# Transformer block: causal linear attention with routed and shared experts

A Trainium2 kernel in raw Bass, and a series of changes to it. Each change is traced through the code, then its result is given.

The kernel normalizes 2048 rows, runs causal linear attention in eight units (four groups of 512 rows, two halves of the features), adds the projection to the input, and then adds top-2 routed experts and a shared expert. Matrix operands are split into a high part, by the Scalar engine, and a low part, by GpSimd or the Vector engine, and three products replace one. The sync queue loads weights into raw buffers that share memory with `e_raw`, `xg` and slots of `work`, and reloads a buffer when the counts of `e_hi_s` and `e_lo_s` say it has been split. Each compute engine runs its own loop over the units, and counted semaphores such as `o_hi`, `o_lo`, `num_s` and `proj_ready` order the engines. Routing runs on the Vector engine between units and builds its one-hot tables in `xg` and `hot_mem`.

## The inputs

The reference program's inputs, by name, type and shape:

~~~text
L0_attn_x: float32 [4, 512, 256]
L0_attn_W_qkv: float32 [768, 256]
L0_attn_W_out: float32 [256, 256]
L0_ffn_w_router: float32 [256, 8]
L0_ffn_w_gate: float32 [8, 256, 176]
L0_ffn_w_up: float32 [8, 256, 176]
L0_ffn_w_down: float32 [8, 176, 256]
L0_ffn_ws_gate: float32 [256, 352]
L0_ffn_ws_up: float32 [256, 352]
L0_ffn_ws_down: float32 [352, 256]
~~~

## The kernel

This version passes the check below. Parts that the changes do not touch are left out, as marked.

~~~python
from contextlib import ExitStack
import concourse.bass as bass
from concourse import mybir
F32 = mybir.dt.float32
F32R = mybir.dt.float32r
F16 = mybir.dt.float16
I32 = mybir.dt.int32
ALU = mybir.AluOpType
ACT = mybir.ActivationFunctionType
AX = mybir.AxisListType.X
EARLY = 3
P = 128
T = 2048
D = 256
KD = D // P
NT = T // P
GT = 512
NG = T // GT
TG = GT // P
E = 8
F = 176
FH = F // 2
FS = 352
SCH = [(0, 128), (128, 128), (256, 96)]
NS = 39
SCALE = 2.5
HD_SCALE = 0.25
EPS_LN = 1e-5
EPS_ATT = 1e-9
C_ID, C_TRI, C_DESC, C_RESET, C_THR, C_I40, C_I128, C_TOK, C_END = (
    0, 128, 256, 264, 392, 408, 448, 576, 608)
W_OUT = KD * 3 * D
W_SDN = KD * 2 * FS
W_COLS = W_SDN + 3 * D
EG = KD * 2 * F
ED = 2 * D
B_K, B_V, B_Q, B_PROJ, B_ROUTE = 0, 1, 2, 6, 7
L_OFF, R_OFF, T_OFF, TAB_OFF = 0, 128, 256, 384
W_EQ, W_EK, W_RQ, W_RK, W_NUM, W_P, W_KC, W_KVC, W_SLOTS = range(0, 18, 2)
UNITS = 2 * NG
CHUNKS = 3 * NG
WD = (0, W_OUT, W_OUT + KD * D)
WS = (0, W_SDN, W_SDN + 2 * D, W_COLS)
WS_ROWS = (P, P, SCH[2][1])
def wait_if(eng, s, n):
    if not (isinstance(n, int) and n <= 0):
        eng.wait_ge(s, n)
def proj_bank(n):
    return B_ROUTE if n in (5, 7) else B_PROJ
def build(nc, x, consts, wr, wqkv, wout, wsgu, wsdn_a, wsdn_b, egu, edn, out):
    xn_dram = nc.dram_tensor("xn_rows", (T, D), F32).ap()
    y_dram = nc.dram_tensor("y_rows", (NS * P, D), F32).ap()
    with ExitStack() as ctx:
        def sb(name, shape, dt):
            return ctx.enter_context(nc.sbuf_tensor(name, shape, dt))
        def sem(name):
            return ctx.enter_context(nc.semaphore(name))
        ps = ctx.enter_context(nc.psum_tensor("ps", [P, 8, 512], F32))
# ... lines 59 to 70 left out
        e_raw = sb("e_raw", [P, EG + ED], F32)
        t_hi = sb("t_hi", [P, 4, GT], F32R)
        t_lo = sb("t_lo", [P, 4, GT], F32R)
        work = sb("work", [P, W_SLOTS, GT], F32)
        xg = sb("xg", [P, 4, D], F32)
        cst = sb("cst", [P, C_END], F32)
        ones = sb("ones", [P, P], F32)
        stats = sb("stats", [P, TG, 6], F32)
        mv = sb("mv", [P, NT, 2], F32)
        std = sb("std", [P, NT], F32)
        rz = sb("rz", [P, NT, E], F32)
        rp = sb("rp", [P, NT, E], F32)
        rc = sb("rc", [P, NT, E], F32)
        m1 = sb("m1", [P, NT, E], F32)
        m2 = sb("m2", [P, NT, E], F32)
        small = sb("small", [P, 8, NT], F32)
        wgt = sb("wgt", [P, 2, NT], F32)
        pm_i = sb("pm_i", [P, 2 * NT], I32)
        eps_col = sb("eps_col", [P, 1], F32)
        slot = sb("slot", [P, 2 * NT], F32)
        slot_i = sb("slot_i", [P, 2 * NT], I32)
        pm = sb("pm", [P, 2 * NT], F16)
        jm = sb("jm", [P, 2 * NT], F16)
        hot_mem = sb("hot_mem", [P, 2 * NT * NS], F16)
        tok_i = sb("tok_i", [P, NS], I32)
        etab_f = sb("etab_f", [1, NS], F32)
        etab = sb("etab", [1, NS + 2], I32)
        x_in = [sem(f"x_in{g}") for g in range(NG)]
        cst_in, wr_in, wd_in, ws_in = (sem(n) for n in ("cst_in", "wr_in", "wd_in", "ws_in"))
        e_in = [sem(f"e_in{e}") for e in range(E)]
        xn_out, acc_out = sem("xn_out"), sem("acc_out")
        stat_s, var_ready, std_ready, rstd_ready, xn_ready = (
            sem(n) for n in ("stat_s", "var_ready", "std_ready", "rstd_ready", "xn_ready"))
        tr_ready, xT_hi_ready, xT_lo_ready, logits_ready = (
            sem(n) for n in ("tr_ready", "xT_hi_ready", "xT_lo_ready", "logits_ready"))
        ones_ready, wr_hi_s, wr_lo_s = sem("ones_ready"), sem("wr_hi_s"), sem("wr_lo_s")
        wd_hi_s, wd_lo_s, ws_hi_s, ws_lo_s, e_hi_s, e_lo_s = (
            sem(n) for n in ("wd_hi_s", "wd_lo_s", "ws_hi_s", "ws_lo_s", "e_hi_s", "e_lo_s"))
        k_ready, v_ready, q_ready, k_act, q_act = (
            sem(n) for n in ("k_ready", "v_ready", "q_ready", "k_act", "q_act"))
        phik_s, kv_s, kc_s, kvc_s, phiq_s = (sem(n) for n in ("phik_s", "kv_s", "kc_s", "kvc_s", "phiq_s"))
        den_s, num_s, ln_s, rec_s, out_s, o_hi, o_lo = (
            sem(n) for n in ("den_s", "num_s", "ln_s", "rec_s", "out_s", "o_hi", "o_lo"))
        proj_ready, acc_done = sem("proj_ready"), sem("acc_done")
        rt, z_ready, ez_ready, mask_ready, prefix_ready = (
            sem(n) for n in ("rt", "z_ready", "ez_ready", "mask_ready", "prefix_ready"))
        hot_ready, hot_used, tab_ready, tok_ready, etab_ready, slots_ready = (
            sem(n) for n in ("hot_ready", "hot_used", "tab_ready", "tok_ready", "etab_ready", "slots_ready"))
        gathered = [sem(f"gathered{b}") for b in range(4)]
        xt_ready, xt_hi_s, xt_lo_s, gu_ready, silu_s, h_s = (
            sem(n) for n in ("xt_ready", "xt_hi_s", "xt_lo_s", "gu_ready", "silu_s", "h_s"))
        ht_ready, ht_hi_s, ht_lo_s, y_ready, y_copied = (
            sem(n) for n in ("ht_ready", "ht_hi_s", "ht_lo_s", "y_ready", "y_copied"))
        y_stored = [sem(f"y_stored{b}") for b in range(2)]
        g_ready, u_ready, s_silu, s_h, s_hi, s_lo, down_ready = (
            sem(n) for n in ("g_ready", "u_ready", "s_silu", "s_h", "s_hi", "s_lo", "down_ready"))
        y_in = [sem(f"y_in{b}") for b in range(4)]
        add1, add2, fin_s = sem("add1"), sem("add2"), sem("fin_s")
        lg_ready, lg_copied = sem("lg_ready"), sem("lg_copied")
        def flat(i, n=1):
            return work[:, i:i + n, :].rearrange("p a b -> p (a b)")
        ws_raw = flat(0, 5)[:, 0:W_COLS]
        xn_rows = flat(W_KC, 4).rearrange("p (i d) -> p i d", d=D)
        hotj = hot_mem[:].rearrange("p (i n) -> p i n", n=NS)
        before_hot = hot_mem[:].bitcast(F32)
        tot = before_hot[:, 0:E * NT].rearrange("p (e t) -> p e t", e=E)
        etab_w = before_hot[0:1, E * NT:E * (NT + NS)].rearrange("p (j e) -> p j e", e=E)
        def raw_expert(e):
            if e % 2 == 0 or e == E - 1:
                return e_raw[:, 0:EG], e_raw[0:FH, EG:EG + ED]
            return xg[:].rearrange("p b d -> p (b d)")[:, 0:EG], work[0:FH, W_EQ + 1, :]
        wd_raw = flat(W_NUM, 4)
        lg = work[0:E, W_RQ + 1:W_RK + 2:2, :]
        s_buf = work[:, W_KC, 0:2 * F].rearrange("p (b f) -> p b f", b=2)
        h_buf = work[:, W_KC + 1, 0:2 * F].rearrange("p (b f) -> p b f", b=2)
        y_buf = work[:, W_P, :].rearrange("p (b f) -> p b f", b=2)
        def xt(t, b):
            return t[:, 0, b * D:(b + 1) * D]
        def ht(t, b):
            return t[0:FH, 1, b * D:(b + 1) * D]
        yg = flat(W_KVC, 2).rearrange("p (b d) -> p b d", b=4)
        def s_ring(t, i):
            if i % 6 < 4:
                return t[:, i % 6, :]
            e = (eg_hi, eg_lo)[t is t_lo]
            return e[:, (i % 6 - 4) * GT:(i % 6 - 3) * GT]
        block = ctx.enter_context(nc.Block())
        @block.sync
        def _(sp):
            xv = x.rearrange("(t p) d -> p t d", p=P)
            ov = out.rearrange("(t p) d -> p t d", p=P)
            nv = xn_dram.rearrange("(t p) d -> p t d", p=P)
            yv = y_dram.rearrange("(t p) d -> p t d", p=P)
            sp.dma_start(x_acc[:, 0:TG, :], xv[:, 0:TG, :]).then_inc(x_in[0], 16)
            sp.dma_start(cst[:], consts).then_inc(cst_in, 16)
            sp.dma_start(wr_raw[:], wr).then_inc(wr_in, 16)
            for g in range(1, NG):
                sp.dma_start(x_acc[:, g * TG:(g + 1) * TG, :],
                             xv[:, g * TG:(g + 1) * TG, :]).then_inc(x_in[g], 16)
            sp.dma_start(wd_raw[:, 0:W_OUT], wqkv).then_inc(wd_in, 16)
            sp.dma_start(wd_raw[:, W_OUT:W_OUT + KD * D], wout).then_inc(wd_in, 16)
            def expert(e):
                if e >= 2:
                    before = e - 2 if e < E - 1 else e - 1
                    sp.wait_ge(e_hi_s, 2 * before + 2)
                    sp.wait_ge(e_lo_s, 2 * before + 2)
                g, d = raw_expert(e)
                sp.dma_start(g, egu[:, e, :]).then_inc(e_in[e], 16)
                sp.dma_start(d, edn[:, e, :]).then_inc(e_in[e], 16)
            expert(0)
            expert(1)
            for g in range(NG):
                sp.wait_ge(xn_ready, TG * (g + 1))
                sp.dma_start(nv[:, g * TG:(g + 1) * TG, :],
                             xn_rows[:, TG * (g % 2):TG * (g % 2 + 1), :]).then_inc(xn_out, 16)
                if g < NG - 1:
                    sp.wait_ge(xn_out, 16 * (g + 1))
            for e in range(2, E):
                expert(e)
            sp.wait_ge(o_lo, 2 * NG)
            sp.dma_start(ws_raw[:, 0:W_SDN], wsgu).then_inc(ws_in, 16)
            sp.dma_start(ws_raw[:, W_SDN:W_SDN + 2 * D], wsdn_a).then_inc(ws_in, 16)
            sp.dma_start(ws_raw[0:SCH[2][1], W_SDN + 2 * D:W_COLS], wsdn_b).then_inc(ws_in, 16)
            with sp.Fori(0, NS // 2) as j:
                for b in range(2):
                    sp.wait_ge(y_copied, j * 2 + (b + 1))
                    sp.dma_start(yv[:, bass.ds(j * 2 + b, 1), :],
                                 y_buf[:, b:b + 1, :]).then_inc(y_stored[b], 16)
            sp.wait_ge(y_copied, NS)
            sp.dma_start(yv[:, NS - 1:NS, :], y_buf[:, 0:1, :]).then_inc(y_stored[0], 16)
            for g in range(NG):
                for h in range(2):
                    sp.wait_ge(fin_s, 2 * g + h + 1)
                    a = TG * g + 2 * h
                    sp.dma_start(ov[:, a:a + 2, :], x_acc[:, a:a + 2, :]).then_inc(acc_out, 16)
            sp.wait_ge(acc_out, 16 * 2 * NG)
            sp.wait_ge(xn_out, 16 * NG)
        @block.gpsimd
        def _(pool):
            q = nc.gpsimd
            q.memset(ones[:], 1.0).then_inc(ones_ready, 1)
            q.memset(eps_col[:], EPS_ATT).then_inc(ones_ready, 1)
            def low(dst, raw, high, done):
                q.tensor_tensor(dst, raw, high.bitcast(F32), ALU.subtract).then_inc(done, 1)
            q.memset(etab[:], 0).then_inc(ones_ready, 1)
            pool.wait_ge(wr_hi_s, 1)
            low(wr_lo[:], wr_raw[:], wr_hi[:], wr_lo_s)
            def expert_low(u):
                pool.wait_ge(e_hi_s, 2 * u + 2)
                g, d = slice(u * EG, (u + 1) * EG), slice(u * ED, (u + 1) * ED)
                raw_g, raw_d = raw_expert(u)
                low(eg_lo[:, g], raw_g, eg_hi[:, g], e_lo_s)
                low(ed_lo[:, d], raw_d, ed_hi[:, d], e_lo_s)
            def gather(t):
                q.indirect_dma_start(
                    out=xg[:, t % 4, :], out_offset=None, in_=xn_dram,
                    in_offset=bass.IndirectOffsetOnAxis(ap=tok_i[:, t:t + 1], axis=0),
                ).then_inc(gathered[t % 4], 16)
            for h in range(2):
                pool.wait_ge(wd_hi_s, h + 1)
                low(w_lo[:, WD[h]:WD[h + 1]], wd_raw[:, WD[h]:WD[h + 1]], w_hi[:, WD[h]:WD[h + 1]], wd_lo_s)
            for e in range(EARLY):
                expert_low(e)
            def out_low(u):
                pool.wait_ge(o_hi, u + 1)
                low(t_lo[:, u % 4, :], work[:, W_NUM + u % 2, :], t_hi[:, u % 4, :], o_lo)
            for u in range(UNITS):
                c = u % 2
                if u >= 2:
                    out_low(u - 2)
                pool.wait_ge(phiq_s, u + 1)
                pool.wait_ge(kc_s, u + 1)
                if u >= 2:
                    pool.wait_ge(out_s, u - 1)
                q.tensor_tensor(work[:, W_P + c, :], work[:, W_RQ + c, :], work[:, W_KC + c, :],
                                ALU.mult).then_inc(den_s, 1)
                pool.wait_ge(kvc_s, u + 1)
                if u >= 2:
                    pool.wait_ge(o_lo, u - 1)
                q.tensor_tensor(work[:, W_NUM + c, :], work[:, W_RQ + c, :], work[:, W_KVC + c, :],
                                ALU.mult).then_inc(num_s, 1)
                if u + EARLY < E:
                    expert_low(u + EARLY)
                if u == UNITS - 2:
                    pool.wait_ge(tok_ready, 1)
                    pool.wait_ge(xn_out, 16 * NG)
                    for t in range(4):
                        gather(t)
            out_low(UNITS - 2)
            def shared_low(h):
                n = WS_ROWS[h]
                pool.wait_ge(ws_hi_s, h + 1)
                low(w_lo[0:n, WS[h]:WS[h + 1]], ws_raw[0:n, WS[h]:WS[h + 1]], w_hi[0:n, WS[h]:WS[h + 1]], ws_lo_s)
            for t in range(4, NS):
                pool.wait_ge(xt_ready, t - 3)
                gather(t)
                if 8 <= t < 11:
                    shared_low(t - 8)
            for b in range(2):
                pool.wait_ge(y_stored[b], 16 * ((NS + 1 - b) // 2))
            for i in range(NT):
# ... lines 272 to 280 left out
        def _(act):
            a = nc.scalar
            def high(dst, raw, done):
                a.activation(dst, raw, ACT.Copy).then_inc(done, 1)
            def sqrt(g):
                act.wait_ge(var_ready, g + 1)
                a.activation(std[:, g * TG:(g + 1) * TG], mv[:, g * TG:(g + 1) * TG, 1],
                             ACT.Sqrt).then_inc(std_ready, 1)
            def xT_high(g):
                for k in range(KD):
                    act.wait_ge(tr_ready, 2 * g + k + 1)
                    high(xT_hi[:, k, g * GT:(g + 1) * GT], ps[:, 3 + (2 * g + k) % 3, :], xT_hi_ready)
            def logits_copy(g):
                act.wait_ge(lg_ready, g + 1)
                if g >= 2:
                    act.wait_ge(logits_ready, g - 1)
                a.activation(lg[:, g % 2, :], ps[0:E, B_PROJ, :], ACT.Copy).then_inc(lg_copied, 1)
            def expert_high(e):
                g, d = slice(e * EG, (e + 1) * EG), slice(e * ED, (e + 1) * ED)
                act.wait_ge(e_in[e], 32)
                raw_g, raw_d = raw_expert(e)
                high(eg_hi[:, g], raw_g, e_hi_s)
                high(ed_hi[:, d], raw_d, e_hi_s)
            def dense_high(h):
                high(w_hi[:, WD[h]:WD[h + 1]], wd_raw[:, WD[h]:WD[h + 1]], wd_hi_s)
# ... lines 306 to 323 left out
            def k_parts(u):
                c, b = u % 2, 3 * (u % 2)
                act.wait_ge(k_ready, u + 1)
                if u >= 2:
                    act.wait_ge(kvc_s, u - 1)
                a.activation(work[:, W_EK + c, :], ps[:, b + B_K, :], ACT.Exp)
                a.activation(work[:, W_RK + c, :], ps[:, b + B_K, :], ACT.Relu).then_inc(k_act, 1)
            def q_parts(u):
                c, b = u % 2, 3 * (u % 2)
                act.wait_ge(q_ready, u + 1)
                if u >= 1:
                    act.wait_ge(phiq_s, u)
                if u >= 2:
                    act.wait_ge(num_s, u - 1)
                a.activation(work[:, W_EQ, :], ps[:, b + B_Q, :], ACT.Exp)
                a.activation(work[:, W_RQ + c, :], ps[:, b + B_Q, :], ACT.Relu).then_inc(q_act, 1)
            def reciprocal(u):
                d = work[:, W_P + u % 2, :]
                act.wait_ge(den_s, u + 1)
                a.activation(d, d, ACT.Ln, bias=eps_col[:, 0:1]).then_inc(ln_s, 1)
                act.wait_ge(ln_s, u + 1)
                a.activation(d, d, ACT.Exp, scale=-1.0).then_inc(rec_s, 1)
            def out_high(u):
                act.wait_ge(out_s, u + 1)
                if u >= 4:
                    act.wait_ge(proj_ready, 2 * ((u - 4) // 2 + 1))
                high(t_hi[:, u % 4, :], work[:, W_NUM + u % 2, :], o_hi)
            a.preload_act_table_set("natural_log_exp_and_others")
            act.wait_ge(ones_ready, 3)
            k_parts(0)
            q_parts(0)
            logits_copy(3)
            expert_high(2)
            for u in range(UNITS + 1):
                if 1 <= u < UNITS:
                    k_parts(u)
                if u >= 2:
                    out_high(u - 2)
                if 1 <= u < UNITS:
                    q_parts(u)
                if u == 0:
                    act.wait_ge(z_ready, 1)
                    a.activation(rz[:], rz[:], ACT.Exp).then_inc(ez_ready, 1)
                if 1 <= u:
                    reciprocal(u - 1)
                if u + EARLY < E:
                    expert_high(u + EARLY)
            def shared_high():
                act.wait_ge(proj_ready, 2 * NG)
                act.wait_ge(ws_in, 48)
                for h in range(3):
                    n = WS_ROWS[h]
                    high(w_hi[0:n, WS[h]:WS[h + 1]], ws_raw[0:n, WS[h]:WS[h + 1]], ws_hi_s)
            def h_high(t, b):
                act.wait_ge(ht_ready, t + 1)
                wait_if(act, y_ready, t - 1)
                high(ht(t_hi, b), ps[0:FH, 4 + b, 0:D], ht_hi_s)
            def x_high(t, b):
                act.wait_ge(xt_ready, t + 1)
                wait_if(act, gu_ready, t - 1)
                high(xt(t_hi, b), ps[:, b, 0:D], xt_hi_s)
            def silu(t, b):
                act.wait_ge(gu_ready, t + 1)
                wait_if(act, h_s, t - 1)
                a.activation(s_buf[:, b, :], ps[:, 2 + b, 0:F], ACT.Silu).then_inc(silu_s, 1)
            def y_copy(t, b, stored):
                act.wait_ge(y_ready, t + 1)
                wait_if(act, y_stored[b], stored)
                a.activation(y_buf[:, b, :], ps[:, 6 + b, 0:D], ACT.Copy).then_inc(y_copied, 1)
            def r_step(j, b, first=False, behind=True, ahead=True):
                t = j * 2 + b
                if ahead:
                    x_high(t + 1, 1 - b)
                silu(t, b)
                if not first:
                    h_high(t - 1, 1 - b)
                if behind:
                    y_copy(t - 2, b, (j - 1) * 16)
# ... lines 402 to 414 left out
            def s_high(i):
                n = SCH[i % 3][1]
                act.wait_ge(s_h, i + 1)
                if i < 6:
                    act.wait_ge(y_ready, NS)
                else:
                    act.wait_ge(down_ready, 2 * ((i - 6) // 3 + 1))
                high(s_ring(t_hi, i)[0:n], work[0:n, 2 + i % 2, :], s_hi)
            act.wait_ge(ws_lo_s, 3)
            for i in range(CHUNKS):
                n = SCH[i % 3][1]
                act.wait_ge(g_ready, i + 1)
                if i >= 2:
                    act.wait_ge(s_h, i - 1)
                a.activation(work[0:n, i % 2, :], ps[0:n, 2 * (i % 2), :], ACT.Silu).then_inc(s_silu, 1)
                if i == 0:
                    y_copy(NS - 1, 0, 16 * (NS // 2))
# ... lines 432 to 435 left out
        def _(dve):
            v = nc.vector
            def low(dst, full, high, done):
                v.tensor_tensor(dst, full, high.bitcast(F32), ALU.subtract).then_inc(done, 1)
            def row_stats(g):
# ... lines 441 to 451 left out
            def normed(g):
# ... lines 453 to 459 left out
                for i in range(g * TG, (g + 1) * TG):
                    v.tensor_scalar(xn_rows[:, i % 8, :], x_acc[:, i, :], mv[:, i, 0:1], std[:, i:i + 1],
                                    ALU.subtract, ALU.mult).then_inc(xn_ready, 1)
            def xT_low(g):
                for k in range(KD):
                    dve.wait_ge(xT_hi_ready, 2 * g + k + 1)
                    cols = slice(g * GT, (g + 1) * GT)
                    low(xT_lo[:, k, cols], ps[:, 3 + (2 * g + k) % 3, :], xT_hi[:, k, cols], xT_lo_ready)
# ... lines 468 to 480 left out
            def link(ins):
                n_rt[0] += 1
                ins.then_inc(rt, 1)
                dve.wait_ge(rt, n_rt[0])
            def over_e(ap):
                return ap.unsqueeze(2).broadcast_to([P, NT, E])
# ... lines 487 to 489 left out
            def route_logits():
                dve.wait_ge(logits_ready, NG)
                link(v.tensor_reduce(mx, logits, AX, ALU.max))
                v.tensor_tensor(rz[:], logits, over_e(mx), ALU.subtract).then_inc(z_ready, 1)
            def first_max(mask, top):
                link(v.tensor_reduce(top, rp[:], AX, ALU.max))
                link(v.tensor_tensor(rc[:], rp[:], over_e(top), ALU.is_equal))
                link(v.tensor_tensor(rc[:], rc[:], desc, ALU.mult))
                link(v.tensor_reduce(c1, rc[:], AX, ALU.max))
                link(v.tensor_tensor(mask, rc[:], over_e(c1), ALU.is_equal))
            def route_top2():
                dve.wait_ge(ez_ready, 1)
                link(v.tensor_reduce(sm, rz[:], AX, ALU.add))
                link(v.reciprocal(sm, sm))
                link(v.tensor_tensor(rp[:], rz[:], over_e(sm), ALU.mult))
                dve.wait_ge(cst_in, 16)
                first_max(m1[:], p1)
                link(v.scalar_tensor_tensor(out=rp[:], in0=m1[:], scalar=-2.0, in1=rp[:],
                                            op0=ALU.mult, op1=ALU.add))
                first_max(m2[:], p2)
                v.tensor_tensor(rz[:], m1[:], m2[:], ALU.add).then_inc(mask_ready, 1)
                link(v.tensor_tensor(ws, p1, p2, ALU.add))
                link(v.reciprocal(ws, ws))
                for k, pk in enumerate((p1, p2)):
                    link(v.scalar_tensor_tensor(out=wgt[:, k, :], in0=pk, scalar=SCALE, in1=ws,
                                                op0=ALU.mult, op1=ALU.mult))
            def route_slots():
# ... lines 517 to 528 left out
                link(v.tensor_tensor(small[:, 7, 0:E], small[:, 6, E:2 * E], small[:, 6, 0:E], ALU.subtract))
                link(v.tensor_scalar(small[:, 7, 0:E], small[:, 7, 0:E], float(P), None, ALU.mult))
                link(v.tensor_tensor(rp[:].rearrange("p t e -> p (t e)"), rp[:].rearrange("p t e -> p (t e)"),
                                     rc[:].rearrange("p t e -> p (t e)"), ALU.subtract))
                link(v.tensor_tensor(cum, cum, small[:, 7, 0:E].unsqueeze(2).broadcast_to([P, E, NT]), ALU.add))
                before = ps[:, B_ROUTE, R_OFF:R_OFF + NT * E].rearrange("p (t e) -> p t e", e=E)
                link(v.tensor_tensor(rc[:], before, cum.rearrange("p e t -> p t e"), ALU.add))
                for k, m in enumerate((m1, m2)):
                    link(v.tensor_tensor(m[:], m[:], rc[:], ALU.mult))
                    link(v.tensor_reduce(slot[:, k * NT:(k + 1) * NT], m[:], AX, ALU.add))
                v.tensor_copy(slot_i[:], slot[:]).then_inc(slots_ready, 1)
                dve.wait_ge(slots_ready, 1)
                link(v.tensor_scalar(pm_i[:], slot_i[:], P - 1, None, ALU.bitwise_and))
                link(v.tensor_copy(pm[:], pm_i[:]))
                link(v.tensor_tensor(jm[:], slot[:], pm[:], ALU.subtract))
                link(v.tensor_scalar(jm[:], jm[:], 1.0 / P, None, ALU.mult))
                j40 = cst[0:1, C_I40:C_I40 + NS].unsqueeze(2).broadcast_to([1, NS, E])
                ends = small[0:1, 6, E:2 * E].unsqueeze(1).broadcast_to([1, NS, E])
                link(v.tensor_tensor(etab_w[:], j40, ends, ALU.is_ge))
                link(v.tensor_reduce(etab_f[:], etab_w[:], AX, ALU.add))
                v.tensor_scalar(etab[:, 2:NS + 2], etab_f[:], float(E - 1), None, ALU.min).then_inc(etab_ready, 1)
            hotp = xg[:].rearrange("p b d -> p (b d)").bitcast(F16).rearrange("p (i s) -> p i s", s=P)
            def route_hot(k):
                if k == 0:
                    dve.wait_ge(e_lo_s, 2 * (E - 2))
                    i40 = cst[:, C_I40:C_I40 + NS].unsqueeze(1).broadcast_to([P, 2 * NT, NS])
                    link(v.tensor_tensor(hotj[:], jm[:].unsqueeze(2).broadcast_to([P, 2 * NT, NS]), i40, ALU.is_equal))
                    tok = cst[:, C_TOK:C_TOK + 2 * NT].unsqueeze(2).broadcast_to([P, 2 * NT, NS])
                    link(v.tensor_tensor(hotj[:], hotj[:], tok, ALU.mult))
                else:
                    dve.wait_ge(hot_used, 1)
                i128 = cst[:, C_I128:C_I128 + P].unsqueeze(1).broadcast_to([P, NT, P])
                v.tensor_tensor(hotp, pm[:, k * NT:(k + 1) * NT].unsqueeze(2).broadcast_to([P, NT, P]), i128,
                                ALU.is_equal).then_inc(hot_ready, 1)
            def route_table():
                dve.wait_ge(hot_used, 2)
                v.tensor_copy(tok_i[:], ps[:, B_ROUTE, TAB_OFF:TAB_OFF + NS]).then_inc(tok_ready, 1)
            def keys(u):
                c, b = u % 2, 3 * (u % 2)
                ek, rk = work[:, W_EK + c, :], work[:, W_RK + c, :]
                kc, kvc = work[:, W_KC + c, :], work[:, W_KVC + c, :]
                dve.wait_ge(k_act, u + 1)
                v.scalar_tensor_tensor(out=rk, in0=ek, scalar=1.0, in1=rk, op0=ALU.min,
                                       op1=ALU.add).then_inc(phik_s, 1)
                dve.wait_ge(phik_s, u + 1)
                dve.wait_ge(v_ready, u + 1)
                v.tensor_tensor(ek, rk, ps[:, b + B_V, :], ALU.mult).then_inc(kv_s, 1)
                if u >= 2:
                    dve.wait_ge(den_s, u - 1)
                else:
                    dve.wait_ge(xn_out, 16 * NG)
                one = ones[:, 0:1].broadcast_to([P, GT])
                v.tensor_tensor_scan(kc, one, rk, 0.0, ALU.mult,
                                     ALU.add).then_inc(kc_s, 1)
                dve.wait_ge(kv_s, u + 1)
                if u >= 2:
                    dve.wait_ge(num_s, u - 1)
                v.tensor_tensor_scan(kvc, one, ek, 0.0, ALU.mult,
                                     ALU.add).then_inc(kvc_s, 1)
            def queries(u):
                c = u % 2
                rq = work[:, W_RQ + c, :]
                dve.wait_ge(q_act, u + 1)
                v.scalar_tensor_tensor(out=rq, in0=work[:, W_EQ, :], scalar=1.0, in1=rq, op0=ALU.min,
                                       op1=ALU.add).then_inc(phiq_s, 1)
            def divided(u):
                n = work[:, W_NUM + u % 2, :]
                dve.wait_ge(rec_s, u + 1)
                dve.wait_ge(num_s, u + 1)
                v.tensor_tensor(n, n, work[:, W_P + u % 2, :], ALU.mult).then_inc(out_s, 1)
            def out_low(u):
                dve.wait_ge(o_hi, u + 1)
                low(t_lo[:, u % 4, :], work[:, W_NUM + u % 2, :], t_hi[:, u % 4, :], o_lo)
            def add_proj(n):
                dve.wait_ge(proj_ready, n + 1)
                two = x_acc[:, 2 * n:2 * n + 2, :].rearrange("p a b -> p (a b)")
                v.scalar_tensor_tensor(out=two, in0=ps[:, proj_bank(n), :], scalar=HD_SCALE, in1=two, op0=ALU.mult,
                                       op1=ALU.add).then_inc(acc_done, 1)
            dve.wait_ge(ones_ready, 3)
            keys(0)
            queries(0)
            route_logits()
            for u in range(UNITS + 2):
                if 1 <= u < UNITS:
                    keys(u)
                if u >= 4:
                    add_proj(u - 4)
                if 1 <= u < UNITS:
                    queries(u)
                if 1 <= u <= UNITS:
                    divided(u - 1)
                if u == 0:
                    route_top2()
                if u == 2:
                    route_slots()
                if u == 3:
                    route_hot(0)
                if u == 4:
                    route_hot(1)
                if u == 6:
                    route_table()
            def h_low(t, b):
                dve.wait_ge(ht_hi_s, t + 1)
                low(ht(t_lo, b), ps[0:FH, 4 + b, 0:D], ht(t_hi, b), ht_lo_s)
            def x_low(t, b):
                dve.wait_ge(xt_hi_s, t + 1)
                low(xt(t_lo, b), ps[:, b, 0:D], xt(t_hi, b), xt_lo_s)
            def hidden(t, b):
                dve.wait_ge(silu_s, t + 1)
                wait_if(dve, ht_ready, t - 1)
                v.tensor_tensor(h_buf[:, b, :], s_buf[:, b, :], ps[:, 2 + b, F:2 * F], ALU.mult).then_inc(h_s, 1)
            def r_step(j, b, first=False, behind=True, ahead=True):
                t = j * 2 + b
                if ahead:
                    x_low(t + 1, 1 - b)
                hidden(t, b)
                if not first:
                    h_low(t - 1, 1 - b)
            out_low(UNITS - 1)
            x_low(0, 0)
            r_step(0, 0, first=True, behind=False)
            r_step(0, 1, behind=False)
            for n in range(6, 8):
                add_proj(n)
            with dve.Fori(1, NS // 2) as j:
                for b in range(2):
                    r_step(j, b)
            r_step(NS // 2, 0, ahead=False)
            h_low(NS - 1, 0)
            def s_hidden(i):
                n = SCH[i % 3][1]
                dve.wait_ge(s_silu, i + 1)
                dve.wait_ge(u_ready, i + 1)
                if i >= 2:
                    dve.wait_ge(s_lo, i - 1)
                v.tensor_tensor(work[0:n, 2 + i % 2, :], work[0:n, i % 2, :], ps[0:n, 2 * (i % 2) + 1, :],
                                ALU.mult).then_inc(s_h, 1)
            def s_low(i):
                n = SCH[i % 3][1]
                dve.wait_ge(s_hi, i + 1)
                low(s_ring(t_lo, i)[0:n], work[0:n, 2 + i % 2, :], s_ring(t_hi, i)[0:n], s_lo)
            def add_routed(i):
                for k in range(2):
                    b = (2 * i + k) % 4
                    dve.wait_ge(y_in[b], 16 * (i // 2 + 1))
                    if k:
                        dve.wait_ge(add1, i + 1)
                    v.scalar_tensor_tensor(out=x_acc[:, i, :], in0=yg[:, b, :], scalar=wgt[:, k, i:i + 1],
                                           in1=x_acc[:, i, :], op0=ALU.mult,
                                           op1=ALU.add).then_inc((add1, add2)[k], 1)
            def add_shared(n):
                dve.wait_ge(down_ready, n + 1)
                dve.wait_ge(add2, 2 * n + 2)
                two = x_acc[:, 2 * n:2 * n + 2, :].rearrange("p a b -> p (a b)")
                g, h = n // 2, n % 2
                v.tensor_tensor(two, two, ps[:, 4 + 2 * (g % 2) + h, :], ALU.add).then_inc(fin_s, 1)
# ... lines 685 to 699 left out
        def _(pe):
            t_ = nc.tensor
            def three(out_ap, ws_, xs_, start, stop):
                t_.matmul(out_ap, ws_[0], xs_[0], start=start, stop=False)
                t_.matmul(out_ap, ws_[0], xs_[1], start=False, stop=False)
                return t_.matmul(out_ap, ws_[1], xs_[0], start=False, stop=stop)
            def rows_to_columns(g):
                for k in range(KD):
                    if 2 * g + k >= 3:
                        pe.wait_ge(xT_lo_ready, 2 * g + k - 2)
                    for i in range(TG):
                        if k == 0:
                            pe.wait_ge(xn_ready, g * TG + i + 1)
                        mm = t_.transpose(ps[:, 3 + (2 * g + k) % 3, i * P:(i + 1) * P],
                                          xn_rows[:, (g * TG + i) % 8, k * P:(k + 1) * P], cst[:, C_ID:C_ID + P])
                    mm.then_inc(tr_ready, 1)
            def logits(g):
                pe.wait_ge(xT_lo_ready, 2 * g + 2)
                if g:
                    pe.wait_ge(lg_copied, g)
                cols = slice(g * GT, (g + 1) * GT)
                for k in range(KD):
                    e8 = slice(k * E, (k + 1) * E)
                    mm = three(ps[0:E, B_PROJ, :], (wr_hi[:, e8], wr_lo[:, e8]),
                               (xT_hi[:, k, cols], xT_lo[:, k, cols]), k == 0, k == KD - 1)
                mm.then_inc(lg_ready, 1)
            def logits_to_rows(g):
                pe.wait_ge(lg_copied, g + 1)
                for i in range(TG):
                    t = g * TG + i
                    mm = t_.transpose(ps[:, B_ROUTE, L_OFF + t * E:L_OFF + (t + 1) * E],
                                      lg[:, g % 2, i * P:(i + 1) * P], cst[0:E, C_ID:C_ID + E])
                mm.then_inc(logits_ready, 1)
            pe.wait_ge(cst_in, 16)
            def qkv(u):
                g, c, b = u // 2, u % 2, 3 * (u % 2)
                cols = slice(g * GT, (g + 1) * GT)
                for bank, part, read, done in ((B_K, 2, k_act, k_ready), (B_V, 4, kv_s, v_ready),
                                               (B_Q, 0, q_act, q_ready)):
                    if u >= 2:
                        pe.wait_ge(read, u - 1)
                    for k in range(KD):
                        w = slice(k * 3 * D + (part + c) * P, k * 3 * D + (part + c + 1) * P)
                        mm = three(ps[:, b + bank, :], (w_hi[:, w], w_lo[:, w]),
                                   (xT_hi[:, k, cols], xT_lo[:, k, cols]), k == 0, k == KD - 1)
                    mm.then_inc(done, 1)
            def project(n):
                g = n // 2
                pe.wait_ge(o_lo, 2 * g + 2)
                pe.wait_ge(wd_lo_s, 2)
                if n == 5:
                    pe.wait_ge(tok_ready, 1)
                elif n:
                    pe.wait_ge(acc_done, n - n // 6)
                for i in range(2):
                    cols = slice((2 * (n % 2) + i) * P, (2 * (n % 2) + i + 1) * P)
                    for c in range(KD):
                        s = (2 * g + c) % 4
                        w = slice(W_OUT + c * D, W_OUT + (c + 1) * D)
                        mm = three(ps[:, proj_bank(n), i * D:(i + 1) * D], (t_hi[:, s, cols], t_lo[:, s, cols]),
                                   (w_hi[:, w], w_lo[:, w]), c == 0, c == KD - 1)
                mm.then_inc(proj_ready, 1)
            def prefix():
                pe.wait_ge(mask_ready, 1)
                pe.wait_ge(ones_ready, 3)
                mask = rz[:].rearrange("p t e -> p (t e)")
                t_.matmul(ps[:, B_ROUTE, R_OFF:R_OFF + NT * E], cst[:, C_TRI:C_TRI + P], mask, start=True, stop=True)
                t_.matmul(ps[:, B_ROUTE, T_OFF:T_OFF + NT * E], ones[:], mask, start=True,
                          stop=True).then_inc(prefix_ready, 1)
            def table(k):
                hotp = xg[:].rearrange("p b d -> p (b d)").bitcast(F16).rearrange("p (i s) -> p i s", s=P)
                pe.wait_ge(hot_ready, k + 1)
                for i in range(NT):
                    mm = t_.matmul(ps[:, B_ROUTE, TAB_OFF:TAB_OFF + NS], hotp[:, i, :], hotj[:, k * NT + i, :],
                                   start=(k == 0 and i == 0), stop=(k == 1 and i == NT - 1))
                mm.then_inc(hot_used, 1)
# ... lines 776 to 790 left out
            for u in range(UNITS):
                if u == 1:
                    pe.wait_ge(xT_lo_ready, 2 * NG)
                if u:
                    qkv(u)
# ... lines 796 to 803 left out
            def x_turn(t, b4, count):
                b = b4 % 2
                pe.wait_ge(gathered[b4], count)
                for k in range(KD):
                    mm = t_.transpose(ps[:, b, k * P:(k + 1) * P], xg[:, b4, k * P:(k + 1) * P],
                                      cst[:, C_ID:C_ID + P])
                mm.then_inc(xt_ready, 1)
            def gate_up(t, b, e):
                pe.wait_ge(xt_lo_s, t + 1)
                for k in range(KD):
                    w = bass.ds(e * EG + k * 2 * F, 2 * F)
                    xs = slice(b * D + k * P, b * D + (k + 1) * P)
                    mm = three(ps[:, 2 + b, 0:2 * F], (t_hi[:, 0, xs], t_lo[:, 0, xs]),
                               (eg_hi[:, w], eg_lo[:, w]), k == 0, k == KD - 1)
                mm.then_inc(gu_ready, 1)
            def h_turn(t, b):
                pe.wait_ge(h_s, t + 1)
                for k in range(2):
                    mm = t_.transpose(ps[0:FH, 4 + b, k * P:(k + 1) * P], h_buf[:, b, k * FH:(k + 1) * FH],
                                      cst[:, C_ID:C_ID + P])
                mm.then_inc(ht_ready, 1)
            def down(t, b, e):
                pe.wait_ge(ht_lo_s, t + 1)
                for k in range(2):
                    w = bass.ds(e * ED + k * D, D)
                    hs = slice(b * D + k * P, b * D + (k + 1) * P)
                    mm = three(ps[:, 6 + b, 0:D], (t_hi[0:FH, 1, hs], t_lo[0:FH, 1, hs]),
                               (ed_hi[:, w], ed_lo[:, w]), k == 0, k == 1)
                mm.then_inc(y_ready, 1)
            def experts_of(j, n=4):
                return nc.values_load_multi_w_load_instructions(
                    etab[0:1, bass.ds(j * 4, n + 2)], engines=[pe.engine], min_val=0, max_val=E - 1,
                    skip_runtime_bounds_check_because="a count of experts, capped at E - 1 when it was made")[1]
            def r_turn(j, n=4, first=False, last=False):
# ... lines 838 to 851 left out
                return e[n:]
            pe.wait_ge(kv_s, UNITS)
            pe.wait_ge(q_act, UNITS)
            x_turn(0, 0, 16)
            project(4)
            project(5)
            pe.wait_ge(etab_ready, 1)
            pe.wait_ge(e_lo_s, 2 * E)
            r_turn(0, first=True)
            with pe.Fori(1, NS // 4) as j:
# ... lines 862 to 915 left out
    def rows(w, k):
        return w.reshape(k, w.shape[0] // k, w.shape[1]).transpose(1, 0, 2).reshape(w.shape[0] // k, -1)
# ... lines 918 to 932 left out
def kernel(**inputs):
# ... lines 934 to 938 left out
    args = [nc.dram_tensor(n, v.shape, F32, kind="ExternalInput").ap() for n, v in arrays.items()]
    out = nc.dram_tensor("out", (T, D), F32, kind="ExternalOutput").ap()
# ... lines 941 to 944 left out
~~~

## The check

Each version is built for the chip and then run in the instruction-level simulator with its race detector on. The run must end, and the outputs must be finite and agree with the reference within bounds. A version can fail by a data race (a PSUM bank conflict among them), a semaphore race, a deadlock, NaN or inf, wrong values, a read of memory that it has not written, or a refusal by the build. The simulator fills memory that was never written with NaN and refuses most reads of bytes that still belong to an earlier tile.

## Change 1, to the kernel above

~~~diff
--- before.py
+++ after.py
@@ -8,6 +8,7 @@
 ALU = mybir.AluOpType
 ACT = mybir.ActivationFunctionType
 AX = mybir.AxisListType.X
+SPLIT_IN = {0: (3,), 1: (4, 5), 2: (6, 7)}
 EARLY = 3
 P = 128
 T = 2048
@@ -136,7 +137,7 @@
         tot = before_hot[:, 0:E * NT].rearrange("p (e t) -> p e t", e=E)
         etab_w = before_hot[0:1, E * NT:E * (NT + NS)].rearrange("p (j e) -> p j e", e=E)
         def raw_expert(e):
-            if e % 2 == 0 or e == E - 1:
+            if e % 2 == 0:
                 return e_raw[:, 0:EG], e_raw[0:FH, EG:EG + ED]
             return xg[:].rearrange("p b d -> p (b d)")[:, 0:EG], work[0:FH, W_EQ + 1, :]
         wd_raw = flat(W_NUM, 4)
@@ -171,9 +172,8 @@
             sp.dma_start(wd_raw[:, W_OUT:W_OUT + KD * D], wout).then_inc(wd_in, 16)
             def expert(e):
                 if e >= 2:
-                    before = e - 2 if e < E - 1 else e - 1
-                    sp.wait_ge(e_hi_s, 2 * before + 2)
-                    sp.wait_ge(e_lo_s, 2 * before + 2)
+                    sp.wait_ge(e_hi_s, 2 * e - 2)
+                    sp.wait_ge(e_lo_s, 2 * e - 2)
                 g, d = raw_expert(e)
                 sp.dma_start(g, egu[:, e, :]).then_inc(e_in[e], 16)
                 sp.dma_start(d, edn[:, e, :]).then_inc(e_in[e], 16)
@@ -249,8 +249,8 @@
                     pool.wait_ge(o_lo, u - 1)
                 q.tensor_tensor(work[:, W_NUM + c, :], work[:, W_RQ + c, :], work[:, W_KVC + c, :],
                                 ALU.mult).then_inc(num_s, 1)
-                if u + EARLY < E:
-                    expert_low(u + EARLY)
+                for e in SPLIT_IN.get(u, ()):
+                    expert_low(e)
                 if u == UNITS - 2:
                     pool.wait_ge(tok_ready, 1)
                     pool.wait_ge(xn_out, 16 * NG)
@@ -366,8 +366,8 @@
                     a.activation(rz[:], rz[:], ACT.Exp).then_inc(ez_ready, 1)
                 if 1 <= u:
                     reciprocal(u - 1)
-                if u + EARLY < E:
-                    expert_high(u + EARLY)
+                for e in SPLIT_IN.get(u, ()):
+                    expert_high(e)
             def shared_high():
                 act.wait_ge(proj_ready, 2 * NG)
                 act.wait_ge(ws_in, 48)
@@ -550,7 +550,7 @@
             hotp = xg[:].rearrange("p b d -> p (b d)").bitcast(F16).rearrange("p (i s) -> p i s", s=P)
             def route_hot(k):
                 if k == 0:
-                    dve.wait_ge(e_lo_s, 2 * (E - 2))
+                    dve.wait_ge(e_lo_s, 2 * E)
                     i40 = cst[:, C_I40:C_I40 + NS].unsqueeze(1).broadcast_to([P, 2 * NT, NS])
                     link(v.tensor_tensor(hotj[:], jm[:].unsqueeze(2).broadcast_to([P, 2 * NT, NS]), i40, ALU.is_equal))
                     tok = cst[:, C_TOK:C_TOK + 2 * NT].unsqueeze(2).broadcast_to([P, 2 * NT, NS])
~~~

The change loads expert 7 into `xg` and `work` slot `W_EQ + 1`, runs the expert splits earlier by `SPLIT_IN`, and raises the `e_lo_s` wait in `route_hot`. Two things are to be checked: whether each `expert_low` and `expert_high` can finish before `route_hot(0)` needs `e_lo_s` at `2 * E`, and whether each raw buffer is fully read before `expert` reloads it under `2 * e - 2`.

Scalar iteration 2 ends with `expert_high(6)` and `expert_high(7)`. Their loads need counts of 10 and 12, which iteration 1 of the Scalar and GpSimd loops supplies. GpSimd iteration 2 ends with `expert_low(6)` and `expert_low(7)`. Before them it asks the Vector engine for `phiq_s`, `kc_s` and `kvc_s` at 3 and `out_s` at 1. Those come from `keys(2)`, `queries(2)` and `divided(0)`, all ahead of `route_hot(0)` at `u == 3`. Scalar iteration 2 asks that engine for less: `kvc_s` at 1, `out_s` at 1 and `phiq_s` at 2. The sixteenth `e_lo_s` increment therefore needs nothing behind the wait for `2 * E`.

`raw_expert` now chooses by parity, so expert e follows expert e - 2, and `2 * e - 2` equals `2 * (e - 2) + 2`. Splits go in rising order with two increments each. The Trainium skill's PSUM page calls these engines' queues strict FIFO, with engine-attached updates firing on completion. For expert 7 the count 12 thus means that expert 5's reads of `xg` and slot `W_EQ + 1` are over. The wait for 16 covers expert 7's reads before `hotp` is written into `xg`.

Verdict: it passes the check.

Result: the version passed the check.

## Change 2, to the kernel above

~~~diff
--- before.py
+++ after.py
@@ -81,7 +81,7 @@
         rz = sb("rz", [P, NT, E], F32)
         rp = sb("rp", [P, NT, E], F32)
         rc = sb("rc", [P, NT, E], F32)
-        m1 = sb("m1", [P, NT, E], F32)
+        m1_mem = sb("m1", [P, NT * E], F32)
         m2 = sb("m2", [P, NT, E], F32)
         small = sb("small", [P, 8, NT], F32)
         wgt = sb("wgt", [P, 2, NT], F32)
@@ -126,11 +126,14 @@
             sem(n) for n in ("g_ready", "u_ready", "s_silu", "s_h", "s_hi", "s_lo", "down_ready"))
         y_in = [sem(f"y_in{b}") for b in range(4)]
         add1, add2, fin_s = sem("add1"), sem("add2"), sem("fin_s")
+        o_lo_last = sem("o_lo_last")
         lg_ready, lg_copied = sem("lg_ready"), sem("lg_copied")
         def flat(i, n=1):
             return work[:, i:i + n, :].rearrange("p a b -> p (a b)")
         ws_raw = flat(0, 5)[:, 0:W_COLS]
         xn_rows = flat(W_KC, 4).rearrange("p (i d) -> p i d", d=D)
+        m1 = m1_mem[:].rearrange("p (t e) -> p t e", e=E)
+        c16 = m1_mem[:].bitcast(F16)[:, 0:C_END - C_I40]
         hotj = hot_mem[:].rearrange("p (i n) -> p i n", n=NS)
         before_hot = hot_mem[:].bitcast(F32)
         tot = before_hot[:, 0:E * NT].rearrange("p (e t) -> p e t", e=E)
@@ -187,7 +190,8 @@
                     sp.wait_ge(xn_out, 16 * (g + 1))
             for e in range(2, E):
                 expert(e)
-            sp.wait_ge(o_lo, 2 * NG)
+            sp.wait_ge(o_lo, UNITS - 3)
+            sp.wait_ge(o_lo_last, 3)
             sp.dma_start(ws_raw[:, 0:W_SDN], wsgu).then_inc(ws_in, 16)
             sp.dma_start(ws_raw[:, W_SDN:W_SDN + 2 * D], wsdn_a).then_inc(ws_in, 16)
             sp.dma_start(ws_raw[0:SCH[2][1], W_SDN + 2 * D:W_COLS], wsdn_b).then_inc(ws_in, 16)
@@ -236,7 +240,7 @@
                 low(t_lo[:, u % 4, :], work[:, W_NUM + u % 2, :], t_hi[:, u % 4, :], o_lo)
             for u in range(UNITS):
                 c = u % 2
-                if u >= 2:
+                if 2 <= u < UNITS - 1:
                     out_low(u - 2)
                 pool.wait_ge(phiq_s, u + 1)
                 pool.wait_ge(kc_s, u + 1)
@@ -244,6 +248,8 @@
                     pool.wait_ge(out_s, u - 1)
                 q.tensor_tensor(work[:, W_P + c, :], work[:, W_RQ + c, :], work[:, W_KC + c, :],
                                 ALU.mult).then_inc(den_s, 1)
+                if u == UNITS - 1:
+                    break
                 pool.wait_ge(kvc_s, u + 1)
                 if u >= 2:
                     pool.wait_ge(o_lo, u - 1)
@@ -254,9 +260,10 @@
                 if u == UNITS - 2:
                     pool.wait_ge(tok_ready, 1)
                     pool.wait_ge(xn_out, 16 * NG)
-                    for t in range(4):
-                        gather(t)
-            out_low(UNITS - 2)
+                    gather(0)
+                    gather(1)
+            gather(2)
+            gather(3)
             def shared_low(h):
                 n = WS_ROWS[h]
                 pool.wait_ge(ws_hi_s, h + 1)
@@ -550,14 +557,15 @@
             hotp = xg[:].rearrange("p b d -> p (b d)").bitcast(F16).rearrange("p (i s) -> p i s", s=P)
             def route_hot(k):
                 if k == 0:
+                    link(v.tensor_copy(c16, cst[:, C_I40:C_END]))
                     dve.wait_ge(e_lo_s, 2 * (E - 2))
-                    i40 = cst[:, C_I40:C_I40 + NS].unsqueeze(1).broadcast_to([P, 2 * NT, NS])
+                    i40 = c16[:, 0:NS].unsqueeze(1).broadcast_to([P, 2 * NT, NS])
                     link(v.tensor_tensor(hotj[:], jm[:].unsqueeze(2).broadcast_to([P, 2 * NT, NS]), i40, ALU.is_equal))
-                    tok = cst[:, C_TOK:C_TOK + 2 * NT].unsqueeze(2).broadcast_to([P, 2 * NT, NS])
+                    tok = c16[:, C_TOK - C_I40:C_TOK - C_I40 + 2 * NT].unsqueeze(2).broadcast_to([P, 2 * NT, NS])
                     link(v.tensor_tensor(hotj[:], hotj[:], tok, ALU.mult))
                 else:
                     dve.wait_ge(hot_used, 1)
-                i128 = cst[:, C_I128:C_I128 + P].unsqueeze(1).broadcast_to([P, NT, P])
+                i128 = c16[:, C_I128 - C_I40:C_I128 - C_I40 + P].unsqueeze(1).broadcast_to([P, NT, P])
                 v.tensor_tensor(hotp, pm[:, k * NT:(k + 1) * NT].unsqueeze(2).broadcast_to([P, NT, P]), i128,
                                 ALU.is_equal).then_inc(hot_ready, 1)
             def route_table():
@@ -598,7 +606,7 @@
                 v.tensor_tensor(n, n, work[:, W_P + u % 2, :], ALU.mult).then_inc(out_s, 1)
             def out_low(u):
                 dve.wait_ge(o_hi, u + 1)
-                low(t_lo[:, u % 4, :], work[:, W_NUM + u % 2, :], t_hi[:, u % 4, :], o_lo)
+                low(t_lo[:, u % 4, :], work[:, W_NUM + u % 2, :], t_hi[:, u % 4, :], o_lo_last)
             def add_proj(n):
                 dve.wait_ge(proj_ready, n + 1)
                 two = x_acc[:, 2 * n:2 * n + 2, :].rearrange("p a b -> p (a b)")
@@ -608,15 +616,23 @@
             keys(0)
             queries(0)
             route_logits()
-            for u in range(UNITS + 2):
-                if 1 <= u < UNITS:
+            for u in range(UNITS):
+                if 1 <= u:
                     keys(u)
-                if u >= 4:
+                if 4 <= u:
                     add_proj(u - 4)
-                if 1 <= u < UNITS:
+                if 1 <= u:
                     queries(u)
-                if 1 <= u <= UNITS:
+                if u == UNITS - 1:
+                    out_low(u - 2)
+                if 1 <= u:
                     divided(u - 1)
+                if u == UNITS - 1:
+                    dve.wait_ge(phiq_s, UNITS)
+                    dve.wait_ge(kvc_s, UNITS)
+                    dve.wait_ge(o_lo_last, 1)
+                    v.tensor_tensor(work[:, W_NUM + 1, :], work[:, W_RQ + 1, :], work[:, W_KVC + 1, :],
+                                    ALU.mult).then_inc(num_s, 1)
                 if u == 0:
                     route_top2()
                 if u == 2:
@@ -644,8 +660,12 @@
                 hidden(t, b)
                 if not first:
                     h_low(t - 1, 1 - b)
+            out_low(UNITS - 2)
+            add_proj(4)
+            divided(UNITS - 1)
+            add_proj(5)
+            x_low(0, 0)
             out_low(UNITS - 1)
-            x_low(0, 0)
             r_step(0, 0, first=True, behind=False)
             r_step(0, 1, behind=False)
             for n in range(6, 8):
@@ -745,7 +765,9 @@
                     mm.then_inc(done, 1)
             def project(n):
                 g = n // 2
-                pe.wait_ge(o_lo, 2 * g + 2)
+                pe.wait_ge(o_lo, min(2 * g + 2, UNITS - 3))
+                if g >= 2:
+                    pe.wait_ge(o_lo_last, 2 * g - 3)
                 pe.wait_ge(wd_lo_s, 2)
                 if n == 5:
                     pe.wait_ge(tok_ready, 1)
~~~

The change moves the last numerator product and `out_low(5)` and `out_low(6)` to the Vector engine, counts its `out_low` calls on `o_lo_last`, and keeps float16 constants in the memory of `m1`. Two things are to be checked: whether the `o_lo` and `o_lo_last` waits cover every write and read of `t_lo` and `W_NUM`, and whether `m1` is dead when `c16` is written.

GpSimd runs `out_low` for units 0 to 4, so `o_lo` ends at 5; the Vector engine runs units 5, 6 and 7, so `o_lo_last` ends at 3. `project` for g = 2 reads units 4 and 5 and waits for 5 and 1; for g = 3 it waits for 5 and 3, as the sync queue does. Unit 5 reuses `t_lo` slot 1: `out_high(5)` waits for `proj_ready` at 2, and `out_low(5)` waits for `o_hi` at 6. Slots 2 and 3 go through `proj_ready` at 4. `x_low(0, 0)` writes slot 0 after `add_proj(5)`, which waits for `proj_ready` at 6. `project(4)` needs `o_lo_last` at 1 and `acc_done` at 4, and the Vector queue supplies both before it reaches `add_proj(4)`. `dve.wait_ge(o_lo_last, 1)` puts unit 5's read of `W_NUM + 1` before unit 7's product overwrites it.

`m1` is last used in `route_slots`, in iteration 2, where its product with `rc` and the reduction into `slot` both pass through `link`, which waits on `rt`. `route_hot(0)` writes `c16` in iteration 3. It takes 200 float16 values, 400 of 512 bytes, and `link` completes it before `i40`, `tok` and `i128` are read. `jm`, `pm` and `hotj` were float16 already.

Verdict: it passes the check.

Result: the version passed the check.

## Change 3, on top of change 1

This one passes the check and is taken as given; a later change starts from it.

~~~diff
--- before.py
+++ after.py
@@ -185,7 +185,9 @@
                              xn_rows[:, TG * (g % 2):TG * (g % 2 + 1), :]).then_inc(xn_out, 16)
                 if g < NG - 1:
                     sp.wait_ge(xn_out, 16 * (g + 1))
-            for e in range(2, E):
+                if g >= 1:
+                    expert(g + 1)
+            for e in range(NG + 1, E):
                 expert(e)
             sp.wait_ge(o_lo, 2 * NG)
             sp.dma_start(ws_raw[:, 0:W_SDN], wsgu).then_inc(ws_in, 16)
~~~

## Change 4, on top of change 2

~~~diff
--- before.py
+++ after.py
@@ -240,7 +240,7 @@
                 low(t_lo[:, u % 4, :], work[:, W_NUM + u % 2, :], t_hi[:, u % 4, :], o_lo)
             for u in range(UNITS):
                 c = u % 2
-                if 2 <= u < UNITS - 1:
+                if u >= 2:
                     out_low(u - 2)
                 pool.wait_ge(phiq_s, u + 1)
                 pool.wait_ge(kc_s, u + 1)
~~~

The change lets the GpSimd loop call `out_low(u - 2)` in its last iteration as well. Two things are to be checked: whether `t_lo[:, 1, :]` for unit 5 has one writer, or writers ordered by a semaphore, and whether GpSimd's read of `work[:, W_NUM + 1, :]` is ordered before the Vector engine overwrites that slot.

At u = 7 GpSimd now issues `out_low(5)`, which writes `t_lo` slot 5 % 4 = 1 and increments `o_lo`. At `u == UNITS - 1` the Vector engine issues its own `out_low(u - 2)`, unit 5 again, into the same slot, and increments `o_lo_last`. Each waits for `o_hi` at 6, which the Scalar engine's `out_high(5)` supplies. That one increment releases both and orders neither behind the other. The Vector engine's waits on `den_s` and `num_s` before this point ask for 6, which GpSimd reaches in iteration 5. Slot 1 has two unordered writers, a data race on `t_lo`.

After `divided(6)` the Vector engine waits for `o_lo_last` at 1, its own subtraction, and writes unit 7's product over `work[:, W_NUM + 1, :]`. That wait does not cover GpSimd's read, which is a second fault. It lies later on the Vector queue, so the double write is met first. The two subtractions name the same operands; a late GpSimd read of unit 7's product would store a wrong low part.

Verdict: it fails with a data race.

Result: the version failed with a data race.

~~~text
RaceCondition: Single-core race (core 0)
WRITE(t_lo) without proper synchronization with prior op WRITE(t_lo) which is Pool instruction #49, but this WRITE is only synchronized with Pool instructions through #43.
Prior Instruction I-248 :  PL TensorTensor wait:S[o_hi]>=6 out=[dt.float32r@t_lo_set+512:[[2048, 128], [1, 512]]] in=[dt.float32@work_set+4608:[[8192, 128], [1, 512]], dt.float32@t_hi_set+512:[[2048, 128], [1, 512]]] op=AluOpType.subtract  update:S[o_lo]++1
Current Instruction I-1198 : DVE TensorTensor wait:S[o_hi]>=6 out=[dt.float32r@t_lo_set+512:[[2048, 128], [1, 512]]] in=[dt.float32@work_set+4608:[[8192, 128], [1, 512]], dt.float32@t_hi_set+512:[[2048, 128], [1, 512]]] op=AluOpType.subtract  update:S[o_lo_last]++1
~~~

## Change 5, on top of change 3

~~~diff
--- before.py
+++ after.py
@@ -137,7 +137,7 @@
         tot = before_hot[:, 0:E * NT].rearrange("p (e t) -> p e t", e=E)
         etab_w = before_hot[0:1, E * NT:E * (NT + NS)].rearrange("p (j e) -> p j e", e=E)
         def raw_expert(e):
-            if e % 2 == 0:
+            if e % 2 == 0 or e == E - 1:
                 return e_raw[:, 0:EG], e_raw[0:FH, EG:EG + ED]
             return xg[:].rearrange("p b d -> p (b d)")[:, 0:EG], work[0:FH, W_EQ + 1, :]
         wd_raw = flat(W_NUM, 4)
~~~

The change makes `raw_expert` place expert 7 in `e_raw` again, instead of `xg` and `work` slot `W_EQ + 1`. Two things are to be checked: whether the waits at `2 * e - 2` in `expert(7)` cover the last reads of the expert that occupied `e_raw` before it, and whether `route_hot` still waits for the last reads of `xg`.

`raw_expert(7)` is now `e_raw`, and the expert that occupies it before is 6. `expert(7)` waits for `e_hi_s` and `e_lo_s` at `2 * e - 2`, which is 12. With two increments per expert, 12 is the end of expert 5, which sits in `xg`. Expert 6's splits bring 13 and 14, and they begin only once `e_in[6]` reaches 32. The sync queue therefore issues `expert(6)` at 10 and `expert(7)` at 12, and neither wait implies that expert 6's load has landed. Both loads write the same columns of `e_raw`. The Trainium skill's DMA page states that two transfers through one engine and queue are not ordered in their writes, so the shared queue gives no protection.

`route_hot` waits for `e_lo_s` at 16, and expert 5, the last occupant of `xg`, is split by 12, so `hotp` is safe. The race is on `e_raw`. The splits of expert 6 also read it unguarded, but they follow its load, so the two writes are met first. `expert_high(6)` can split a mixture of two experts.

Verdict: it fails with a data race.

Result: the version failed with a data race.

~~~text
RaceCondition: Single-core race (core 0)
WRITE(e_raw) without proper synchronization with prior op WRITE(e_raw) that updates e_in6 to 16, but this WRITE only waited on e_in6 >= 0. Both are SDMA packets (numbered per (queue, engine) ring, over the whole run, in the order their producers registered them): prior is packets on HWDGE queue of SP (qSPDynamicHW) engines 0,1,2,3,4,5,6,7,8,9,10,11,12,13,14,15 (#24 on engine 0); current is packets on HWDGE queue of SP (qSPDynamicHW) engines 0,1,2,3,4,5,6,7,8,9,10,11,12,13,14,15 (#26 on engine 0): same ring (engine 0), but no packet from #24 up to (not including) #26 carries DMB or WB, and a bi [cut]
[cut]
~~~
